# A change to a kernel

A Trainium2 kernel in Tile for eight cores. Each change is traced through the code before it is run; then its result is given, and at the end why.

## The inputs

From the reference program:

~~~python
kernel_name = 'mk_conv_attn_hybrid_d2_conv_nchw128_38bfab'
~~~

The reference program's inputs, by name, type and shape, before any split over the cores:

~~~text
x: bfloat16 [32, 128, 32, 32]
L0_conv_gamma: bfloat16 [128]
L0_conv_beta: bfloat16 [128]
L0_conv_w_in: bfloat16 [256, 128]
L0_conv_b_in: bfloat16 [256]
L0_conv_w_ih: bfloat16 [512, 256]
L0_conv_b_ih: bfloat16 [512]
L0_conv_w_hh: bfloat16 [512, 512]
L0_conv_b_hh: bfloat16 [512]
L0_conv_w_out: bfloat16 [128, 512]
L0_conv_b_out: bfloat16 [128]
L1_attn_Wq: bfloat16 [128, 128]
L1_attn_bq: bfloat16 [128]
L1_attn_Wk: bfloat16 [128, 128]
L1_attn_bk: bfloat16 [128]
L1_attn_Wv: bfloat16 [128, 128]
L1_attn_bv: bfloat16 [128]
L1_attn_Wo: bfloat16 [128, 128]
L1_attn_bo: bfloat16 [128]
L1_attn_Ws: bfloat16 [128, 1]
L1_attn_bs: bfloat16 [1]
L1_ffn_gate_w: bfloat16 [64, 128]
L1_ffn_gate_b: bfloat16 [64]
L1_ffn_weight1: bfloat16 [64, 129, 512]
L1_ffn_weight2: bfloat16 [64, 513, 128]
~~~

## The kernel

This version passes the check below. Parts that the changes do not touch are left out, as marked.

~~~python
import numpy as np
import ml_dtypes
from concourse import mybir
import concourse.bass as bass
import concourse.tile as tile
from concourse.kernels.custom_comms.mesh import tile_mesh_allgather_device, tile_mesh_alltoall_device
F32 = mybir.dt.float32
BF = mybir.dt.bfloat16
F16 = mybir.dt.float16
I32 = mybir.dt.int32
AF = mybir.ActivationFunctionType
OP = mybir.AluOpType
AX = mybir.AxisListType
PE = mybir.EngineType.PE
ACT = mybir.EngineType.Activation
NCORES = 8
NB = 4
S = 1024
SEG = 16
L = S // SEG
WU = 36
NCOL = SEG * NB
GR = 8
CC = GR * NCOL
SW = 32
SWU = 96
NIT = 13
NEG = -1.0e30
CLAMP = -1.0e29
DECAY = float(np.exp(np.float32(-0.1)))
GROUPS = [list(range(8))]
ORD = [(0, 0), (1, 1), (1, 0), (0, 2), (1, 2), (2, 0), (0, 1), (0, 3),
       (1, 3), (2, 2), (2, 1), (2, 3), (3, 0), (3, 1), (3, 3), (3, 2)]
LAST = {m: [o for o in ORD if o[0] == m][-1] for m in range(4)}
def input_shard_spec():
    c8 = ("core_a", "core_b", "hbm")
    return {"x": (c8, None, None, None),
            "L1_ffn_weight1": (c8, None, None),
            "L1_ffn_weight2": (c8, None, None)}
def _consts():
# ... lines 41 to 56 left out
    perm = np.zeros((3, 128, 128), np.float32)
    dmask = np.zeros((128, 32), np.float32)
    idx = {}
    for b in range(NB):
        for w in range(32):
            idx[(b, w)] = b * 32 + w
    for (b, w), p in idx.items():
        dmask[p, w] = 1.0
        for j in range(3):
            if w - 1 - j >= 0:
                perm[j, idx[(b, w - 1 - j)], p] = 1.0
    return g, np.concatenate([m0, m1, m2], axis=1), grow.reshape(128, 256), perm, dmask
def kernel(tc, ins, outs):
    nc = tc.nc
    out = outs[0]
    g_np, mask_np, grow_np, perm_np, dmask_np = _consts()
    g_t = nc.inline_tensor(g_np, name="cst_g")
    mask_t = nc.inline_tensor(mask_np.astype(ml_dtypes.bfloat16), name="cst_mask")
    grow_t = nc.inline_tensor(grow_np.astype(ml_dtypes.bfloat16), name="cst_grow")
    perm_t = nc.inline_tensor(perm_np, name="cst_perm")
    dmask_t = nc.inline_tensor(dmask_np, name="cst_dmask")
    id_bf_t = nc.inline_tensor(np.eye(128, dtype=ml_dtypes.bfloat16), name="cst_idb")
    id_h_t = nc.inline_tensor(np.eye(128, dtype=np.float16), name="cst_idh")
    with tc.sbuf_pool(name="keep", bufs=1) as kp:
        _body(tc, nc, ins, out, kp, g_t, mask_t, grow_t, id_bf_t, id_h_t, perm_t, dmask_t)
def _col(ap):
    return ap.rearrange("(p o) -> p o", o=1)
def _rowv(ap):
    return ap.rearrange("(o f) -> o f", o=1)
def _body(tc, nc, ins, out, kp, g_t, mask_t, grow_t, id_bf_t, id_h_t, perm_t, dmask_t):
    V, A, G, T = nc.vector, nc.scalar, nc.gpsimd, nc.tensor
    X = kp.tile([128, NB, S], BF, name="X")
# ... lines 89 to 91 left out
    idb = kp.tile([128, 128], BF, name="idb")
    idh = kp.tile([128, 128], F16, name="idh")
    nc.scalar.dma_start(out=idb[:], in_=id_bf_t[:, :])
    nc.scalar.dma_start(out=idh[:], in_=id_h_t[:, :])
    def colv(name, key=None):
        t = kp.tile([128, 1], F32, name=name + "_c")
        nc.gpsimd.dma_start(out=t[:], in_=_col(ins[key or name]))
        return t
    gamma, beta = colv("L0_conv_gamma"), colv("L0_conv_beta")
    bq, bk = colv("L1_attn_bq"), colv("L1_attn_bk")
    bob_r = kp.tile([2, 128], BF, name="bob_r")
    nc.gpsimd.dma_start(out=bob_r[0:1, :], in_=_rowv(ins["L0_conv_b_out"]))
    nc.gpsimd.dma_start(out=bob_r[1:2, :], in_=_rowv(ins["L1_attn_bo"]))
    WsB = kp.tile([128, 128], F32, name="WsB")
    wsum = kp.tile([128, 1], F32, name="wsum")
    bs_c = kp.tile([128, 1], F32, name="bs_c")
    perm = kp.tile([128, 3, 128], F32, name="perm")
    nc.gpsimd.dma_start(out=perm[:], in_=perm_t[:, :, :].rearrange("j p q -> p j q"))
    dmask = kp.tile([128, 32], F32, name="dmask")
    nc.gpsimd.dma_start(out=dmask[:], in_=dmask_t[:, :])
    b_in = kp.tile([128, 2], F32, name="b_in")
    nc.gpsimd.dma_start(out=b_in[:], in_=ins["L0_conv_b_in"].rearrange("(m p) -> p m", p=128))
    bh2 = kp.tile([128, 2, 4], F32, name="bh2")
    nc.gpsimd.dma_start(out=bh2[:, 0, :], in_=ins["L0_conv_b_ih"].rearrange("(m p) -> p m", p=128))
    nc.gpsimd.dma_start(out=bh2[:, 1, :], in_=ins["L0_conv_b_hh"].rearrange("(m p) -> p m", p=128))
    bh = kp.tile([128, 4], F32, name="bh")
    V.tensor_tensor(bh[:], bh2[:, 0, :], bh2[:, 1, :], OP.add)
    ws_r = kp.tile([1, 129], BF, name="ws_r")
    nc.gpsimd.dma_start(out=ws_r[:, 0:128], in_=ins["L1_attn_Ws"].rearrange("p o -> o p"))
    nc.gpsimd.dma_start(out=ws_r[:, 128:129], in_=_col(ins["L1_attn_bs"]))
    bv_c = kp.tile([128, 1], BF, name="bv_c")
    nc.gpsimd.dma_start(out=bv_c[:], in_=_col(ins["L1_attn_bv"]))
    Wq = kp.tile([128, 128], BF, name="Wq")
    Wk = kp.tile([128, 128], BF, name="Wk")
    nc.gpsimd.dma_start(out=Wq[:], in_=ins["L1_attn_Wq"][:, :])
    nc.gpsimd.dma_start(out=Wk[:], in_=ins["L1_attn_Wk"][:, :])
    maskc = kp.tile([128, 640], BF, name="maskc")
    nc.gpsimd.dma_start(out=maskc[:], in_=mask_t[:, :])
    grow0 = kp.tile([128, 8, 32], BF, name="grow0")
    nc.gpsimd.dma_start(out=grow0[:], in_=grow_t[:, :].rearrange("p (n s) -> p n s", s=32))
    bqs = kp.tile([128, 1], F32, name="bqs")
    V.tensor_scalar(bqs[:], bq[:], float(1.0 / np.sqrt(128.0)), None, OP.mult)
    ones_bf = kp.tile([128, 128], BF, name="ones_bf")
    V.memset(ones_bf[:], 1.0)
    inv128 = kp.tile([128, 128], BF, name="inv128")
    V.memset(inv128[:], 1.0 / 128.0)
    WinT = kp.tile([128, 256], BF, name="WinT")
    WihT = kp.tile([128, 2, 512], BF, name="WihT")
    WhhT = kp.tile([128, 4, 512], BF, name="WhhT")
    WoutT = kp.tile([128, 4, 128], BF, name="WoutT")
    gwz = kp.tile([128, 2, 128], BF, name="gwz")
    Wvo = kp.tile([128, 128], F16, name="Wvo")
    bvo = kp.tile([1, 128], BF, name="bvo")
    b1T = kp.tile([128, 4, 8], F32, name="b1T")
    b2T = kp.tile([128, 8], F32, name="b2T")
    Acoef = kp.tile([128, NB], F32, name="Acoef")
    Bcoef = kp.tile([128, NB], F32, name="Bcoef")
    with tc.sbuf_pool(name="hd", bufs=1) as hp, tc.psum_pool(name="hps", bufs=1) as pp:
        Gm = hp.tile([128, 128], F32, name="Gm")
        nc.scalar.dma_start(out=Gm[:], in_=g_t[:, :])
        w_hh = hp.tile([128, 4, 512], BF, name="w_hh")
        nc.scalar.dma_start(out=w_hh[:], in_=ins["L0_conv_w_hh"].rearrange("(m p) k -> p m k", p=128))
        w_ih = hp.tile([128, 4, 256], BF, name="w_ih")
        nc.scalar.dma_start(out=w_ih[:], in_=ins["L0_conv_w_ih"].rearrange("(m p) k -> p m k", p=128))
        w_in = hp.tile([128, 2, 128], BF, name="w_in")
        nc.scalar.dma_start(out=w_in[:], in_=ins["L0_conv_w_in"].rearrange("(m p) k -> p m k", p=128))
        w_out = hp.tile([128, 512], BF, name="w_out")
        nc.scalar.dma_start(out=w_out[:], in_=ins["L0_conv_w_out"][:, :])
        Wv = hp.tile([128, 128], BF, name="Wv")
        nc.scalar.dma_start(out=Wv[:], in_=ins["L1_attn_Wv"][:, :])
        Wo = hp.tile([128, 128], BF, name="Wo")
        nc.scalar.dma_start(out=Wo[:], in_=ins["L1_attn_Wo"][:, :])
        gw = hp.tile([64, 128], BF, name="gw")
        nc.scalar.dma_start(out=gw[:], in_=ins["L1_ffn_gate_w"][:, :])
        b1r = hp.tile([8, 512], BF, name="b1r")
        nc.scalar.dma_start(out=b1r[:], in_=ins["L1_ffn_weight1"][:, 128, :])
        b2r = hp.tile([8, 128], BF, name="b2r")
        nc.scalar.dma_start(out=b2r[:], in_=ins["L1_ffn_weight2"][:, 512, :])
        st = hp.tile([128, NB, 2, 6], F32, name="st")
        mv = hp.tile([128, NB, 2], F32, name="mv")
        q2 = hp.tile([128, NB, 2], F32, name="q2")
# ... lines 173 to 180 left out
        gps = pp.tile([128, NB, 2], F32, name="gps")
        T.matmul(gps[:].rearrange("p a b -> p (a b)"), lhsT=Gm[:], rhs=q2[:].rearrange("p a b -> p (a b)"), start=True, stop=True)
        gs = hp.tile([128, NB, 2], F32, name="gs")
        V.tensor_copy(gs[:], gps[:])
        tmp = hp.tile([128, NB], F32, name="tmp")
        r = hp.tile([128, NB], F32, name="r")
        epsc = kp.tile([128, 1], F32, name="epsc")
# ... lines 188 to 192 left out
        dm = hp.tile([128, NB], F32, name="dm")
        V.tensor_tensor(dm[:], m_, gs[:, :, 0], OP.subtract)
        V.tensor_tensor(dm[:], dm[:], r[:], OP.mult)
        e2 = hp.tile([128, NB], F32, name="e2")
        V.tensor_tensor(e2[:], v_, r[:], OP.mult)
        V.tensor_tensor(e2[:], e2[:], r[:], OP.mult)
        t2 = hp.tile([128, NB], F32, name="t2")
        V.tensor_tensor(t2[:], dm[:], dm[:], OP.mult)
        V.tensor_tensor(e2[:], e2[:], t2[:], OP.add)
        mine = hp.tile([128, 2], F32, name="mine")
        every = hp.tile([128, 8, 2], F32, name="every")
# ... lines 204 to 209 left out
        bnst = hp.tile([128, 2], F32, name="bnst")
        V.tensor_reduce(bnst[:], every[:].rearrange("p r f -> p f r"), AX.X, OP.add)
        V.tensor_scalar(bnst[:], bnst[:], 1.0 / 32.0, None, OP.mult)
        bv2 = hp.tile([128, 1], F32, name="bv2")
# ... lines 214 to 220 left out
        c0 = hp.tile([128, 1], F32, name="c0")
# ... lines 222 to 224 left out
        ptp = [pp.tile([128, 8, 128], BF, name=f"ptp{i}") for i in range(2)]
# ... lines 226 to 244 left out
        wsp = pp.tile([128, 129], F32, name="wsp")
        T.matmul(wsp[:], lhsT=ones_bf[0:1, 0:128], rhs=ws_r[:], start=True, stop=True)
        V.tensor_copy(WsB[:], wsp[:, 0:128])
        V.tensor_copy(bs_c[:], wsp[:, 128:129])
        V.tensor_reduce(wsum[:], WsB[:], AX.X, OP.add)
        wvt = hp.tile([128, 128], BF, name="wvt")
        pt = pp.tile([128, 8, 128], BF, name="ptx")
# ... lines 252 to 262 left out
        pvo = pp.tile([128, 2, 128], F32, name="pvo")
# ... lines 264 to 267 left out
    NT = NB * 8
    L16 = kp.tile([128, NB, S], F16, name="L16")
    QT = kp.tile([128, NB, S], F16, name="QT")
    KT = kp.tile([128, NB, S], F16, name="KT")
    TT = kp.tile([128, NT, 128], F32, name="TT")
    W1 = kp.tile([128, 8, 512], BF, name="W1")
    nc.gpsimd.dma_start(out=W1[:], in_=ins["L1_ffn_weight1"][:, 0:128, :].rearrange("e d h -> d e h"))
    W2 = kp.tile([128, 8, 4, 128], BF, name="W2")
    for j in range(4):
        nc.gpsimd.dma_start(out=W2[:, :, j, :], in_=ins["L1_ffn_weight2"][:, j * 128:(j + 1) * 128, :].rearrange("e p o -> p e o"))
    MV = kp.tile([128, 32, 2], F32, name="MV")
    RS = kp.tile([128, 32], F32, name="RS")
    NMR = kp.tile([128, 32], F32, name="NMR")
    CW = kp.tile([128, 32], F32, name="CW")
    SCALE = float(1.0 / np.sqrt(128.0))
    def seg_view(ap):
        return ap.rearrange("p b t -> p (b t)").rearrange("p (q t) -> p t q", t=L)
    def rsqrt_newton(dst, src, n, pool):
        v = pool.tile([128, n], F32, name="nw_v")
        y = pool.tile([128, n], F32, name="nw_y")
        a = pool.tile([128, n], F32, name="nw_a")
        V.tensor_scalar(v[:], src, 1e-5, None, OP.add)
        V.tensor_single_scalar(y[:].bitcast(I32), v[:].bitcast(I32), 1, OP.logical_shift_right)
        V.tensor_scalar(y[:].bitcast(I32), y[:].bitcast(I32), -1.0, float(0x5F3759DF), OP.mult, OP.add)
        for i in range(3):
            V.tensor_tensor(a[:], y[:], y[:], OP.mult)
            V.scalar_tensor_tensor(a[:], a[:], -0.5, v[:], OP.mult, OP.mult)
            V.scalar_tensor_tensor(dst if i == 2 else y[:], a[:], 1.5, y[:], OP.add, OP.mult)
    NS = WU + L
    with tc.sbuf_pool(name="rn", bufs=1) as rp:
        Hb = rp.tile([128, 4, NB, S], F16, name="Hb")
        inp = rp.tile([128, 2, L, NCOL], F16, name="inp")
        biasT = rp.tile([128, 4, 512], F32, name="biasT")
        for m in range(4):
            V.tensor_copy(biasT[:, m, :], bh[:, m:m + 1].to_broadcast([128, 512]))
        hz = rp.tile([128, 4, NB, SEG], F16, name="hz")
        G.memset(hz[:], 0.0)
        with tc.psum_pool(name="xgp", bufs=1) as xp, tc.psum_pool(name="wps", bufs=2) as wp, \
                tc.psum_pool(name="tpp", bufs=1) as tpp, tc.sbuf_pool(name="cw", bufs=2) as cw, \
                tc.sbuf_pool(name="hwp", bufs=6) as hwp:
            xb = [xp.tile([128, 512], F32, name=f"xb{i}") for i in range(5)]
            bank = {}
# ... lines 310 to 312 left out
            for c in range(NS // 2):
# ... lines 314 to 317 left out
                for mm in range(4):
                    bank[(mm, c)] = (xb[cur_bank[mm]], (c - start_of[mm]) * 2 * NCOL, c == start_of[mm])
            st8 = {}
            def grp_xn(g):
                xn = cw.tile([128, GR, NB, SEG], F16, name="xn")
                xv = seg_view(X[:])
                for b in range(NB):
                    G.tensor_scalar(xn[:, :, b, :], xv[:, g * GR:(g + 1) * GR, b * SEG:(b + 1) * SEG],
                                    Acoef[:, b:b + 1], Bcoef[:, b:b + 1], OP.mult, OP.add)
                st8[g] = xn
            def grp_z(g, k):
                zp = wp.tile([128, 512], F32, name="w")
                T.matmul(zp[:], lhsT=WinT[:, k * 128:(k + 1) * 128], rhs=st8[g][:].rearrange("p t b s -> p (t b s)"), start=True, stop=True)
                th = cw.tile([128, 512], F32, name="th")
                A.activation(th[:], zp[:], AF.Tanh, bias=b_in[:, k:k + 1])
                V.scalar_tensor_tensor(inp[:, k, g * GR:(g + 1) * GR, :].rearrange("p t q -> p (t q)"), zp[:], b_in[:, k:k + 1], th[:], OP.add, OP.subtract)
            def refill(c):
                for m in range(4):
                    bt, _, fresh = bank[(m, c)]
                    if fresh:
                        V.tensor_copy(bt[:], biasT[:, m, :])
            def xg(c, i):
                m, k = (c + 1 + i // 2) % 4, i % 2
                bt, col, _ = bank[(m, c)]
                t = (2 * c - WU) % L
                T.matmul(bt[:, col:col + 2 * NCOL], lhsT=WihT[:, k, m * 128:(m + 1) * 128],
                         rhs=inp[:, k, t:t + 2, :].rearrange("p t q -> p (t q)"), start=False, stop=False, skip_group_check=True)
            ln = {}
            def ln_mm(i):
                if i % 4 == 0:
                    ln["o"] = wp.tile([128, 512], F32, name="w")
                o = ln["o"][:, (i % 4) * 128:(i % 4 + 1) * 128]
                T.matmul(o, lhsT=X[:].rearrange("p b t -> p (b t)")[:, i::32], rhs=idb[:], start=(i % 4 == 0), stop=False, skip_group_check=True)
                T.matmul(o, lhsT=ones_bf[0:1, 0:128], rhs=bob_r[0:1, :], start=False, stop=False, skip_group_check=True)
                for k in range(4):
                    T.matmul(o, lhsT=Hb[:, k].rearrange("p b t -> p (b t)")[:, i::32], rhs=WoutT[:, k, :], start=False, stop=(k == 3), skip_group_check=True)
            def ln_stat(g):
                o = ln["o"]
                ln["ot"] = o
                for u in range(4):
                    i = g * 4 + u
                    sb = cw.tile([128, 6], F32, name="sb")
                    V.bn_stats(sb[:], o[:, u * 128:(u + 1) * 128])
                    V.bn_aggr(MV[:, i, :], sb[:])
                sl = slice(g * 4, g * 4 + 4)
                rsqrt_newton(RS[:, sl], MV[:, sl, 1], 4, cw)
                V.scalar_tensor_tensor(NMR[:, sl], MV[:, sl, 0], -1.0, RS[:, sl], OP.mult, OP.mult)
                for u in range(4):
                    i = g * 4 + u
                    jk = cw.tile([128, 128], F32, name="jk")
                    V.tensor_tensor_reduce(jk[:], o[:, u * 128:(u + 1) * 128], WsB[:], 1.0, 0.0, OP.mult, OP.add, CW[:, i:i + 1])
            def ln_l(g):
                o = ln["ot"]
                lt = cw.tile([128, 4, 128], F16, name="lt")
                for u in range(4):
                    i = g * 4 + u
                    A.activation(lt[:, u, :], o[:, u * 128:(u + 1) * 128], AF.Identity, bias=NMR[:, i:i + 1], scale=RS[:, i:i + 1])
                ln["lt"] = lt
            def ln_tr(g):
                pt = tpp.tile([128, 4, 128], F16, name="pt")
                for u in range(4):
                    T.transpose(pt[:, u, :], ln["lt"][:, u, :], idh[:])
                lv = L16[:].rearrange("p b (w t) -> p t (b w)", t=32)
                V.tensor_copy(lv[:, g * 4:(g + 1) * 4, :], pt[:])
            need = {}
            order = [(L - WU) // GR + j for j in range((WU + GR - 1) // GR + 1)]
            order = [g % 8 for g in range((L - WU) // GR, (L - WU) // GR + 8)]
            first = GR - (L - WU) % GR
            with tc.manual_schedule(engines={PE, ACT}):
                for j in range(2):
                    grp_xn(order[j])
                    grp_z(order[j], 0)
                    grp_z(order[j], 1)
                for x in xb:
                    T.matmul(x[:], lhsT=idh[:], rhs=idh[:, 0:1].to_broadcast([128, 512]), start=True, stop=False, skip_group_check=True)
                refill(0)
                for i in range(8):
                    xg(0, i)
                hprev = None
                for n in range(NS):
                    t = n - WU
                    c = n // 2
                    hw = hwp.tile([128, 4, NB, SEG], F16, name="hw") if t != -1 else hz
                    for (m, k) in ORD:
# ... lines 402 to 406 left out
                        if LAST[m] == (m, k):
                            if t == -1:
                                A.activation(hz[:, m, :, 1:], ps.rearrange("p (b s) -> p b s", s=SEG)[:, :, 0:SEG - 1], AF.Tanh)
                            else:
                                A.activation(hw[:, m].rearrange("p b s -> p (b s)"), ps, AF.Tanh)
                    hprev = (lambda hw: lambda k: hw[:, k].rearrange("p b s -> p (b s)"))(hw)
                    if t >= 0:
                        G.tensor_copy(Hb[:].rearrange("p k b t -> p (k b t)").rearrange("p (x t) -> p t x", t=L)[:, t, :],
                                      hw[:].rearrange("p k b s -> p (k b s)"))
# ... lines 416 to 420 left out
                    for j in range(2, 8):
                        at = first + (j - 1) * GR - 12
                        if n == at:
                            grp_xn(order[j])
                        if n in (at + 2, at + 4):
                            grp_z(order[j], (n - at - 2) // 2)
                    if t >= 33:
                        i = t - 33
                        ln_mm(i)
                        if i % 4 == 3:
                            ln_stat(i // 4)
                        if i >= 6 and i % 4 == 2:
                            ln_l(i // 4 - 1)
                        if i >= 8 and i % 4 == 0:
                            ln_tr(i // 4 - 2)
                ln_mm(31)
                ln_stat(7)
                ln_tr(6)
                ln_l(7)
                ln_tr(7)
        with tc.psum_pool(name="qps", bufs=3) as wp, tc.psum_pool(name="pps", bufs=1) as pp, tc.sbuf_pool(name="sp", bufs=1) as sp:
            cwin = sp.tile([128, 128], F32, name="cwin")
            cm = cwin[:, SWU:]
            V.scalar_tensor_tensor(cm, MV[:, :, 0], wsum[:], CW[:], OP.mult, OP.subtract)
            V.tensor_tensor(cm, cm, RS[:], OP.mult)
            V.tensor_scalar(cm, cm, -1.0, bs_c[:], OP.mult, OP.add)
            cp = pp.tile([128, 3, 32], F32, name="cp")
            for j in range(3):
                T.matmul(cp[:, 2 - j, :], lhsT=perm[:, j, :], rhs=cm, start=(j == 0), stop=True, skip_group_check=True)
            V.tensor_copy(cwin[:, 0:SWU], cp[:].rearrange("p j t -> p (j t)"))
            keep = sp.tile([128, 129], F32, name="keepm")
            V.memset(keep[:], DECAY)
            V.memset(keep[:, 0:1], 0.0)
            mem = sp.tile([128, 128], F32, name="mem")
            for it in range(NIT):
                V.tensor_tensor_scan(mem[:], keep[:, 0:128], cwin[:], 0.0, OP.mult, OP.add)
                if it < NIT - 1:
                    V.tensor_scalar(keep[:, 1:129], mem[:], 1.0, DECAY, OP.is_lt, OP.mult)
            ind = sp.tile([128, 32], BF, name="ind")
            V.tensor_scalar(ind[:], mem[:, SWU:], 1.0, None, OP.is_ge)
            indall = kp.tile([128, 8, 32], BF, name="indall")
            with tc.collective(replica_groups=GROUPS, shared_outs=[indall[:]], sems=1) as cc:
                (recv,) = cc.sems
                inc = cc.remote_dma_broadcast_einops(indall[:], ind[:], remote_sem=recv, repeat="R p f -> S p R f")
                cc.wait_inc(recv, inc, acquire=[indall[:]])
            for b in range(NB):
                for h in range(2):
                    sl = slice(h * 512, (h + 1) * 512)
                    qp = wp.tile([128, 512], F32, name="w")
                    T.matmul(qp[:], lhsT=Wq[:], rhs=L16[:, b, sl], start=True, stop=True)
                    A.activation(QT[:, b, sl], qp[:], AF.Identity, bias=bqs[:], scale=SCALE)
                    qp = wp.tile([128, 512], F32, name="w")
                    T.matmul(qp[:], lhsT=Wk[:], rhs=L16[:, b, sl], start=True, stop=True)
                    A.activation(KT[:, b, sl], qp[:], AF.Identity, bias=bk[:])
            for b in range(NB):
                for h in range(2):
                    op = wp.tile([128, 512], F32, name="w")
                    for u in range(4):
                        n = h * 4 + u
                        o = op[:, u * 128:(u + 1) * 128]
                        T.matmul(o, lhsT=X[:, b, n * 128:(n + 1) * 128], rhs=idb[:], start=(u == 0), stop=False, skip_group_check=True)
                        T.matmul(o, lhsT=ones_bf[0:2, 0:128], rhs=bob_r[:], start=False, stop=False, skip_group_check=True)
                        for k in range(4):
                            T.matmul(o, lhsT=Hb[:, k, b, n * 128:(n + 1) * 128], rhs=WoutT[:, k, :],
                                     start=False, stop=(k == 3), skip_group_check=True)
                    A.activation(TT[:, b * 8 + h * 4:b * 8 + h * 4 + 4, :].rearrange("p n c -> p (n c)"), op[:], AF.Copy)
    with tc.sbuf_pool(name="tl", bufs=1) as tp:
        with tc.psum_pool(name="tps", bufs=3) as wp, tc.psum_pool(name="tpt", bufs=2) as wt, tc.psum_pool(name="tpo", bufs=2) as wo, \
                tc.sbuf_pool(name="aw", bufs=3) as aw, tc.sbuf_pool(name="a1", bufs=1) as a1:
            KG = a1.tile([128, NB, 32], F16, name="KG")
            LG = a1.tile([128, NB, 32], F16, name="LG")
# ... lines 492 to 497 left out
            Vt = a1.tile([128, NT, 128], F16, name="Vt")
            VG = a1.tile([32, NB, 128], F16, name="VG")
            for b in range(NB):
                for h in range(2):
                    vp = wp.tile([128, 512], F32, name="w")
# ... lines 503 to 507 left out
                vp = wp.tile([128, 512], F32, name="w")
# ... lines 509 to 511 left out
            isum = a1.tile([128, 32], F32, name="isum")
            V.tensor_reduce(isum[:], indall[:].rearrange("p r t -> p t r"), AX.X, OP.add)
            iex = a1.tile([128, 32, 32], BF, name="iex")
            V.tensor_tensor(iex[:], isum[:].unsqueeze(1).to_broadcast([128, 32, 32]),
                            dmask[:].unsqueeze(2).to_broadcast([128, 32, 32]), OP.mult)
            brow = a1.tile([128, S], BF, name="brow")
            for hf in range(2):
                cp = wp.tile([128, 512], F32, name="w")
                T.matmul(cp[:], lhsT=ones_bf[:], rhs=iex[:, hf * 16:(hf + 1) * 16, :].rearrange("p g t -> p (g t)"), start=True, stop=True)
                V.tensor_scalar(brow[:, hf * 512:(hf + 1) * 512], cp[:], 0.5, NEG, OP.is_lt, OP.mult)
            Mn = a1.tile([128, 8, 288], BF, name="Mn")
            bb8 = brow[:].rearrange("p (n k) -> p n k", k=128)
# ... lines 524 to 530 left out
            for n in range(8):
                for b in range(NB):
# ... lines 533 to 536 left out
                    sp = wp.tile([128, 512], F32, name="w")
                    T.matmul(sp[:, c0:256], lhsT=qt, rhs=KT[:, b, (n + 1 - nk) * 128:(n + 1) * 128], start=True, stop=False, skip_group_check=True)
                    T.matmul(sp[:, 256:288], lhsT=qt, rhs=KG[:, b, :], start=False, stop=True, skip_group_check=True)
                    sc = aw.tile([128, 288], F32, name="sc")
                    ml = aw.tile([128, 1], F32, name="ml")
                    V.tensor_tensor_reduce(sc[:, c0:], sp[:, c0:288], Mn[:, n, c0:], 1.0, CLAMP, OP.add, OP.max, ml[:])
                    nm = aw.tile([128, 1], F32, name="nm")
                    G.tensor_scalar(nm[:], ml[:], -1.0, None, OP.mult)
                    p = aw.tile([128, 288], F16, name="p")
                    ls = aw.tile([128, 1], F32, name="ls")
                    A.activation(p[:, c0:], sc[:, c0:], AF.Exp, bias=nm[:], accum_out=ls[:])
                    ptp = wt.tile([128, 3, 128], F16, name="wt")
# ... lines 549 to 551 left out
                    pt = aw.tile([128, 3, 128], F16, name="pt")
                    A.activation(pt[:, 2 - nk:2, :], ptp[:, 2 - nk:2, :], AF.Copy)
                    V.tensor_copy(pt[0:32, 2, :], ptp[0:32, 2, :])
                    op = wo.tile([128, 512], F32, name="wo")
# ... lines 556 to 558 left out
                    rl = aw.tile([128, 1], F32, name="rl")
# ... lines 560 to 562 left out
        with tc.sbuf_pool(name="f1", bufs=1) as f1, tc.sbuf_pool(name="fw", bufs=2) as fw:
            UT = f1.tile([128, NB, S], F16, name="UT")
            UK = f1.tile([128, NT, 128], F16, name="UK")
            E = [f1.tile([128, S], F32, name=f"E{p}") for p in range(2)]
            Sel = [f1.tile([128, S], F16, name=f"Sel{p}") for p in range(2)]
            SelT = [f1.tile([128, 8, 128], F16, name=f"SelT{p}") for p in range(2)]
            rs = [f1.tile([128, 1], F32, name=f"rs{p}") for p in range(2)]
            with tc.psum_pool(name="fps", bufs=3) as wp, tc.psum_pool(name="lgp", bufs=1) as lgp:
                for b in range(NB):
                    mv = fw.tile([128, 8, 2], F32, name="mv")
                    r2 = fw.tile([128, 8], F32, name="r2")
                    n2 = fw.tile([128, 8], F32, name="n2")
                    for n in range(8):
                        sb = fw.tile([128, 6], F32, name="sb")
# ... lines 577 to 582 left out
                    tp8 = wp.tile([128, 8, 128], F16, name="wt")
# ... lines 584 to 586 left out
                for p in range(2):
                    lg = lgp.tile([128, S], F32, name="lg")
# ... lines 589 to 592 left out
                    m8 = fw.tile([128, 8], F32, name="m8")
                    V.max(m8[:], lg[:])
                    nm = fw.tile([128, 1], F32, name="nm")
                    V.tensor_scalar(nm[:], m8[:, 0:1], -1.0, None, OP.mult)
                    sm = fw.tile([128, 1], F32, name="sm")
                    A.activation(E[p][:], lg[:], AF.Exp, bias=nm[:], accum_out=sm[:])
                    V.reciprocal(rs[p][:], sm[:])
                    e8 = fw.tile([128, 8], F32, name="e8")
                    V.max(e8[:], E[p][:])
                    R = fw.tile([128, S], F32, name="R")
                    V.match_replace(R[:], e8[:], E[p][:], 0.0)
                    V.tensor_tensor(Sel[p][:], E[p][:], R[:], OP.subtract)
                    dg = fw.tile([128, 128], F16, name="dg")
                    V.tensor_scalar(dg[:], idh[:], rs[p][:], None, OP.mult)
                    for h in range(2):
                        sp = wp.tile([128, 512], F32, name="w")
# ... lines 609 to 612 left out
            with tc.psum_pool(name="mps", bufs=1) as mp_, tc.psum_pool(name="mp2", bufs=1) as wp:
                pl = mp_.tile([128, NB, 64], F32, name="pl")
# ... lines 615 to 618 left out
                PL = f1.tile([128, 8, 8, NB], F16, name="PL")
                V.tensor_copy(PL[:].rearrange("p o e b -> p b (o e)"), pl[:])
                PX = kp.tile([128, 8, 32], F16, name="PX")
                tile_mesh_alltoall_device(tc, PX[:], PL[:].rearrange("p o e b -> p o (e b)"), replica_groups=GROUPS)
                PXv = PX[:].rearrange("p r (e b) -> p r e b", b=NB)
                HG = f1.tile([128, 4, 8, 32], F16, name="HG")
                hp = mp_.tile([128, 4, 8, 32], F32, name="hp")
# ... lines 626 to 629 left out
                hb = f1.tile([128, 4, 8, 32], F32, name="hb")
# ... lines 631 to 633 left out
                op = mp_.tile([128, 8, 32], F32, name="op")
# ... lines 635 to 638 left out
                OE = f1.tile([128, 8, 8, NB], F16, name="OE")
                V.tensor_tensor(OE[:].rearrange("p r e b -> p e r b"), op[:].rearrange("p e (r b) -> p e r b", b=NB),
                                b2T[:].unsqueeze(2).unsqueeze(3).to_broadcast([128, 8, 8, NB]), OP.add)
                OX = kp.tile([128, 8, 32], F16, name="OX")
                tile_mesh_alltoall_device(tc, OX[:], OE[:].rearrange("p r e b -> p r (e b)"), replica_groups=GROUPS)
                OT = f1.tile([128, NB, 64], F16, name="OT")
                V.tensor_copy(OT[:], OX[:].rearrange("p o (e b) -> p b (o e)", b=NB))
                OZ = f1.tile([128, NB, 128], F16, name="OZ")
                G.memset(OZ[:], 0.0)
                FO = f1.tile([128, NB, S], BF, name="FO")
                for p in range(2):
                    tpx = wp.tile([128, 128], F16, name="wt")
# ... lines 651 to 654 left out
                    for bb in range(2):
                        b = 2 * p + bb
                        for h in range(2):
                            fp = wp.tile([128, 512], F32, name="w")
# ... lines 659 to 662 left out
                            y = fw.tile([128, 4, 128], BF, name="y")
                            i0 = b * 8 + h * 4
                            V.tensor_tensor(y[:], fp[:].rearrange("p (n c) -> p n c", c=128), TT[:, i0:i0 + 4, :], OP.add)
                            yt = wp.tile([128, 4, 128], BF, name="yt")
# ... lines 667 to 669 left out
                ag = nc.dram_tensor("ag_out", [8 * 128, NB * S], BF)
                sd_ = nc.dram_tensor("ag_in", [128, NB * S], BF)
# ... lines 672 to 679 left out
~~~

## The check

Each version is built for the chip and then run in the instruction-level simulator with its race detector on. The run must end, and the outputs must be finite and agree with the reference within bounds. A version can fail by a data race, a semaphore race, a deadlock, NaN or inf, wrong values, a read of memory that it has not written, or a refusal by the build. The simulator fills memory that was never written with NaN and refuses most reads of bytes that still belong to an earlier tile. Tile gives a tile its slot at its first write; tiles of one tag take their slots in the order in which the code first writes them, while other ready work may be reordered; a deadlock over slots is found when the kernel is built.

## Change 1, to the kernel above

~~~diff
--- before.py
+++ after.py
@@ -22,7 +22,6 @@
 NCOL = SEG * NB
 GR = 8
 CC = GR * NCOL
-SW = 32
 SWU = 96
 NIT = 13
 NEG = -1.0e30
@@ -54,17 +53,15 @@
                 grow[:, n, gi] = 0.0
         if n > 1:
             grow[:, n, 16:19] = 0.0
-    perm = np.zeros((3, 128, 128), np.float32)
-    dmask = np.zeros((128, 32), np.float32)
-    idx = {}
+    perm = np.zeros((128, 6, 64), np.float32)
+    dmask = np.zeros((64, 16), np.float32)
     for b in range(NB):
-        for w in range(32):
-            idx[(b, w)] = b * 32 + w
-    for (b, w), p in idx.items():
-        dmask[p, w] = 1.0
-        for j in range(3):
-            if w - 1 - j >= 0:
-                perm[j, idx[(b, w - 1 - j)], p] = 1.0
+        for sg in range(SEG):
+            dmask[b * SEG + sg, sg] = 1.0
+            for j in range(3):
+                for par in range(2):
+                    if sg - j >= 0:
+                        perm[par * 64 + b * SEG + sg - j, j * 2 + par, b * SEG + sg] = 1.0
     return g, np.concatenate([m0, m1, m2], axis=1), grow.reshape(128, 256), perm, dmask
 def kernel(tc, ins, outs):
     nc = tc.nc
@@ -102,12 +99,15 @@
     bob_r = kp.tile([2, 128], BF, name="bob_r")
     nc.gpsimd.dma_start(out=bob_r[0:1, :], in_=_rowv(ins["L0_conv_b_out"]))
     nc.gpsimd.dma_start(out=bob_r[1:2, :], in_=_rowv(ins["L1_attn_bo"]))
+    bo_r = kp.tile([1, 128], BF, name="bo_r")
+    nc.gpsimd.dma_start(out=bo_r[:], in_=_rowv(ins["L1_attn_bo"]))
+    boB = kp.tile([128, 128], F32, name="boB")
     WsB = kp.tile([128, 128], F32, name="WsB")
     wsum = kp.tile([128, 1], F32, name="wsum")
     bs_c = kp.tile([128, 1], F32, name="bs_c")
-    perm = kp.tile([128, 3, 128], F32, name="perm")
-    nc.gpsimd.dma_start(out=perm[:], in_=perm_t[:, :, :].rearrange("j p q -> p j q"))
-    dmask = kp.tile([128, 32], F32, name="dmask")
+    perm = kp.tile([128, 6, 64], F32, name="perm")
+    nc.gpsimd.dma_start(out=perm[:], in_=perm_t[:, :, :])
+    dmask = kp.tile([64, 16], F32, name="dmask")
     nc.gpsimd.dma_start(out=dmask[:], in_=dmask_t[:, :])
     b_in = kp.tile([128, 2], F32, name="b_in")
     nc.gpsimd.dma_start(out=b_in[:], in_=ins["L0_conv_b_in"].rearrange("(m p) -> p m", p=128))
@@ -245,6 +245,9 @@
         wsp = pp.tile([128, 129], F32, name="wsp")
         T.matmul(wsp[:], lhsT=ones_bf[0:1, 0:128], rhs=ws_r[:], start=True, stop=True)
         V.tensor_copy(WsB[:], wsp[:, 0:128])
+        wsp2 = pp.tile([128, 128], F32, name="wsp2")
+        T.matmul(wsp2[:], lhsT=ones_bf[0:1, 0:128], rhs=bo_r[:], start=True, stop=True)
+        V.tensor_copy(boB[:], wsp2[:])
         V.tensor_copy(bs_c[:], wsp[:, 128:129])
         V.tensor_reduce(wsum[:], WsB[:], AX.X, OP.add)
         wvt = hp.tile([128, 128], BF, name="wvt")
@@ -275,6 +278,7 @@
     W2 = kp.tile([128, 8, 4, 128], BF, name="W2")
     for j in range(4):
         nc.gpsimd.dma_start(out=W2[:, :, j, :], in_=ins["L1_ffn_weight2"][:, j * 128:(j + 1) * 128, :].rearrange("e p o -> p e o"))
+    ttd = nc.dram_tensor("tt_scratch", [NB * S, 128], F32)
     MV = kp.tile([128, 32, 2], F32, name="MV")
     RS = kp.tile([128, 32], F32, name="RS")
     NMR = kp.tile([128, 32], F32, name="NMR")
@@ -295,14 +299,14 @@
             V.scalar_tensor_tensor(dst if i == 2 else y[:], a[:], 1.5, y[:], OP.add, OP.mult)
     NS = WU + L
     with tc.sbuf_pool(name="rn", bufs=1) as rp:
-        Hb = rp.tile([128, 4, NB, S], F16, name="Hb")
+        H = rp.tile([128, 4, L, NCOL], F16, name="H")
         inp = rp.tile([128, 2, L, NCOL], F16, name="inp")
         biasT = rp.tile([128, 4, 512], F32, name="biasT")
         for m in range(4):
             V.tensor_copy(biasT[:, m, :], bh[:, m:m + 1].to_broadcast([128, 512]))
         hz = rp.tile([128, 4, NB, SEG], F16, name="hz")
         G.memset(hz[:], 0.0)
-        with tc.psum_pool(name="xgp", bufs=1) as xp, tc.psum_pool(name="wps", bufs=2) as wp, \
+        with tc.psum_pool(name="xgp", bufs=1) as xp, tc.psum_pool(name="wps", bufs=1) as wp, \
                 tc.psum_pool(name="tpp", bufs=1) as tpp, tc.sbuf_pool(name="cw", bufs=2) as cw, \
                 tc.sbuf_pool(name="hwp", bufs=6) as hwp:
             xb = [xp.tile([128, 512], F32, name=f"xb{i}") for i in range(5)]
@@ -317,20 +321,27 @@
                     start_of[m] = c
                 for mm in range(4):
                     bank[(mm, c)] = (xb[cur_bank[mm]], (c - start_of[mm]) * 2 * NCOL, c == start_of[mm])
-            st8 = {}
+            xns, ths = {}, {}
+            zb = wp.tile([128, 4, 128], F32, name="zb")
+            ob = wp.tile([128, 4, 128], F32, name="ob")
+            order = [(2 * c - WU) % L for c in range(L // 2)]
             def grp_xn(g):
-                xn = cw.tile([128, GR, NB, SEG], F16, name="xn")
+                xn = cw.tile([128, GR, NB, SEG], F16, name="xn", bufs=3)
                 xv = seg_view(X[:])
                 for b in range(NB):
                     G.tensor_scalar(xn[:, :, b, :], xv[:, g * GR:(g + 1) * GR, b * SEG:(b + 1) * SEG],
                                     Acoef[:, b:b + 1], Bcoef[:, b:b + 1], OP.mult, OP.add)
-                st8[g] = xn
-            def grp_z(g, k):
-                zp = wp.tile([128, 512], F32, name="w")
-                T.matmul(zp[:], lhsT=WinT[:, k * 128:(k + 1) * 128], rhs=st8[g][:].rearrange("p t b s -> p (t b s)"), start=True, stop=True)
-                th = cw.tile([128, 512], F32, name="th")
-                A.activation(th[:], zp[:], AF.Tanh, bias=b_in[:, k:k + 1])
-                V.scalar_tensor_tensor(inp[:, k, g * GR:(g + 1) * GR, :].rearrange("p t q -> p (t q)"), zp[:], b_in[:, k:k + 1], th[:], OP.add, OP.subtract)
+                xns[g] = xn
+            def z_mm(c, k):
+                t = order[c]
+                T.matmul(zb[:, (2 * c + k) % 4, :], lhsT=WinT[:, k * 128:(k + 1) * 128],
+                         rhs=xns[t // GR][:, t % GR:t % GR + 2].rearrange("p t b s -> p (t b s)"), start=True, stop=True, skip_group_check=True)
+            def z_act(c, k):
+                t = order[c]
+                z = zb[:, (2 * c + k) % 4, :]
+                th = cw.tile([128, 128], F32, name="th", bufs=3)
+                A.activation(th[:], z, AF.Tanh, bias=b_in[:, k:k + 1])
+                V.scalar_tensor_tensor(inp[:, k, t:t + 2, :].rearrange("p t q -> p (t q)"), z, b_in[:, k:k + 1], th[:], OP.add, OP.subtract)
             def refill(c):
                 for m in range(4):
                     bt, _, fresh = bank[(m, c)]
@@ -343,51 +354,70 @@
                 T.matmul(bt[:, col:col + 2 * NCOL], lhsT=WihT[:, k, m * 128:(m + 1) * 128],
                          rhs=inp[:, k, t:t + 2, :].rearrange("p t q -> p (t q)"), start=False, stop=False, skip_group_check=True)
             ln = {}
-            def ln_mm(i):
-                if i % 4 == 0:
-                    ln["o"] = wp.tile([128, 512], F32, name="w")
-                o = ln["o"][:, (i % 4) * 128:(i % 4 + 1) * 128]
-                T.matmul(o, lhsT=X[:].rearrange("p b t -> p (b t)")[:, i::32], rhs=idb[:], start=(i % 4 == 0), stop=False, skip_group_check=True)
-                T.matmul(o, lhsT=ones_bf[0:1, 0:128], rhs=bob_r[0:1, :], start=False, stop=False, skip_group_check=True)
-                for k in range(4):
-                    T.matmul(o, lhsT=Hb[:, k].rearrange("p b t -> p (b t)")[:, i::32], rhs=WoutT[:, k, :], start=False, stop=(k == 3), skip_group_check=True)
-            def ln_stat(g):
-                o = ln["o"]
-                ln["ot"] = o
-                for u in range(4):
-                    i = g * 4 + u
-                    sb = cw.tile([128, 6], F32, name="sb")
-                    V.bn_stats(sb[:], o[:, u * 128:(u + 1) * 128])
-                    V.bn_aggr(MV[:, i, :], sb[:])
+            XT = X[:].rearrange("p b (s t) -> p t (b s)", t=L)
+            def ln_x(j):
+                xp_ = cw.tile([128, 2, NCOL], BF, name="xq", bufs=3)
+                G.tensor_copy(xp_[:], XT[:, 2 * j:2 * j + 2, :])
+                ln[("x", j)] = xp_
+            def ln_mm(j, part):
+                o = ob[:, j % 4, :]
+                hv = lambda k: H[:, k, 2 * j:2 * j + 2, :].rearrange("p t q -> p (t q)")
+                if part == 0:
+                    T.matmul(o, lhsT=ln[("x", j)][:].rearrange("p t q -> p (t q)"), rhs=idb[:], start=True, stop=False, skip_group_check=True)
+                    T.matmul(o, lhsT=ones_bf[0:1, 0:128], rhs=bob_r[0:1, :], start=False, stop=False, skip_group_check=True)
+                    T.matmul(o, lhsT=hv(0), rhs=WoutT[:, 0, :], start=False, stop=False, skip_group_check=True)
+                else:
+                    for k in range(1, 4):
+                        T.matmul(o, lhsT=hv(k), rhs=WoutT[:, k, :], start=False, stop=(k == 3), skip_group_check=True)
+            def ln_cp(j):
+                g = j // 4
+                if j % 4 == 0:
+                    ln[g] = cw.tile([128, 4, 128], F32, name="tq", bufs=3)
+                tq = ln[g][:, j % 4, :]
+                A.activation(tq, ob[:, j % 4, :], AF.Copy)
+                sb = cw.tile([128, 6], F32, name="sb")
+                V.bn_stats(sb[:], tq)
+                V.bn_aggr(MV[:, j, :], sb[:])
+                jk = cw.tile([128, 128], F32, name="jk")
+                V.tensor_tensor_reduce(jk[:], tq, WsB[:], 1.0, 0.0, OP.mult, OP.add, CW[:, j:j + 1])
+            def ln_l(g):
                 sl = slice(g * 4, g * 4 + 4)
                 rsqrt_newton(RS[:, sl], MV[:, sl, 1], 4, cw)
                 V.scalar_tensor_tensor(NMR[:, sl], MV[:, sl, 0], -1.0, RS[:, sl], OP.mult, OP.mult)
-                for u in range(4):
-                    i = g * 4 + u
-                    jk = cw.tile([128, 128], F32, name="jk")
-                    V.tensor_tensor_reduce(jk[:], o[:, u * 128:(u + 1) * 128], WsB[:], 1.0, 0.0, OP.mult, OP.add, CW[:, i:i + 1])
-            def ln_l(g):
-                o = ln["ot"]
                 lt = cw.tile([128, 4, 128], F16, name="lt")
                 for u in range(4):
                     i = g * 4 + u
-                    A.activation(lt[:, u, :], o[:, u * 128:(u + 1) * 128], AF.Identity, bias=NMR[:, i:i + 1], scale=RS[:, i:i + 1])
-                ln["lt"] = lt
+                    G.tensor_scalar(lt[:, u, :], ln[g][:, u, :], RS[:, i:i + 1], NMR[:, i:i + 1], OP.mult, OP.add)
+                ln[("l", g)] = lt
+                G.tensor_tensor(ln[g][:], ln[g][:], boB[:].unsqueeze(1).to_broadcast([128, 4, 128]), OP.add)
+                tv = ttd[:, :].rearrange("(q t) c -> q t c", t=L)
+                for par in range(2):
+                    nc.sync.dma_start(out=tv[:, g * 8 + par:g * 8 + 8:2, :], in_=ln[g][par * 64:par * 64 + 64, :, :])
             def ln_tr(g):
                 pt = tpp.tile([128, 4, 128], F16, name="pt")
                 for u in range(4):
-                    T.transpose(pt[:, u, :], ln["lt"][:, u, :], idh[:])
-                lv = L16[:].rearrange("p b (w t) -> p t (b w)", t=32)
-                V.tensor_copy(lv[:, g * 4:(g + 1) * 4, :], pt[:])
-            need = {}
-            order = [(L - WU) // GR + j for j in range((WU + GR - 1) // GR + 1)]
-            order = [g % 8 for g in range((L - WU) // GR, (L - WU) // GR + 8)]
-            first = GR - (L - WU) % GR
+                    T.transpose(pt[:, u, :], ln[("l", g)][:, u, :], idh[:])
+                V.tensor_copy(seg_view(L16[:])[:, g * 8:g * 8 + 8, :], pt[:].rearrange("p u (r q) -> p (u r) q", r=2))
+            def ln_work(t):
+                j = (t - 2) // 2
+                if t >= 0 and t % 2 == 0 and t // 2 < 32:
+                    ln_x(t // 2)
+                if t >= 2 and j < 32:
+                    ln_mm(j, t % 2)
+                if t >= 4 and t % 2 == 0 and j - 1 < 32:
+                    ln_cp(j - 1)
+                if t >= 11 and (t - 11) % 8 == 0 and (t - 11) // 8 < 8:
+                    ln_l((t - 11) // 8)
+                if t >= 16 and t % 8 == 0 and t // 8 - 2 < 8:
+                    ln_tr(t // 8 - 2)
             with tc.manual_schedule(engines={PE, ACT}):
-                for j in range(2):
-                    grp_xn(order[j])
-                    grp_z(order[j], 0)
-                    grp_z(order[j], 1)
+                gorder = [(((L - WU) // GR) + j) % 8 for j in range(8)]
+                grp_xn(gorder[0])
+                grp_xn(gorder[1])
+                for c in range(3):
+                    for k in range(2):
+                        z_mm(c, k)
+                        z_act(c, k)
                 for x in xb:
                     T.matmul(x[:], lhsT=idh[:], rhs=idh[:, 0:1].to_broadcast([128, 512]), start=True, stop=False, skip_group_check=True)
                 refill(0)
@@ -397,7 +427,7 @@
                 for n in range(NS):
                     t = n - WU
                     c = n // 2
-                    hw = hwp.tile([128, 4, NB, SEG], F16, name="hw") if t != -1 else hz
+                    hw = hwp.tile([128, 4, NCOL], F16, name="hw") if t < -1 else None
                     for (m, k) in ORD:
                         bt, col, _ = bank[(m, c)]
                         ps = bt[:, col + (n % 2) * NCOL:col + (n % 2 + 1) * NCOL]
@@ -407,62 +437,59 @@
                         if LAST[m] == (m, k):
                             if t == -1:
                                 A.activation(hz[:, m, :, 1:], ps.rearrange("p (b s) -> p b s", s=SEG)[:, :, 0:SEG - 1], AF.Tanh)
+                            elif t < 0:
+                                A.activation(hw[:, m, :], ps, AF.Tanh)
                             else:
-                                A.activation(hw[:, m].rearrange("p b s -> p (b s)"), ps, AF.Tanh)
-                    hprev = (lambda hw: lambda k: hw[:, k].rearrange("p b s -> p (b s)"))(hw)
-                    if t >= 0:
-                        G.tensor_copy(Hb[:].rearrange("p k b t -> p (k b t)").rearrange("p (x t) -> p t x", t=L)[:, t, :],
-                                      hw[:].rearrange("p k b s -> p (k b s)"))
+                                A.activation(H[:, m, t, :], ps, AF.Tanh)
+                    if t < -1:
+                        hprev = (lambda hw: lambda k: hw[:, k, :])(hw)
+                    elif t == -1:
+                        hprev = lambda k: hz[:, k].rearrange("p b s -> p (b s)")
+                    else:
+                        hprev = (lambda t: lambda k: H[:, k, t, :])(t)
                     if c + 1 < NS // 2:
                         if n % 2 == 0:
                             refill(c + 1)
                         for i in range(4):
                             xg(c + 1, (n % 2) * 4 + i)
-                    for j in range(2, 8):
-                        at = first + (j - 1) * GR - 12
-                        if n == at:
-                            grp_xn(order[j])
-                        if n in (at + 2, at + 4):
-                            grp_z(order[j], (n - at - 2) // 2)
-                    if t >= 33:
-                        i = t - 33
-                        ln_mm(i)
-                        if i % 4 == 3:
-                            ln_stat(i // 4)
-                        if i >= 6 and i % 4 == 2:
-                            ln_l(i // 4 - 1)
-                        if i >= 8 and i % 4 == 0:
-                            ln_tr(i // 4 - 2)
-                ln_mm(31)
-                ln_stat(7)
-                ln_tr(6)
-                ln_l(7)
-                ln_tr(7)
+                    if n % 8 == 0 and n // 8 + 2 < 8:
+                        grp_xn(gorder[n // 8 + 2])
+                    if n > 0 and (n - 1) // 2 + 3 < L // 2:
+                        z_act((n - 1) // 2 + 3, (n - 1) % 2)
+                    if c + 3 < L // 2:
+                        z_mm(c + 3, n % 2)
+                    ln_work(t)
+                for t in range(L, L + 17):
+                    ln_work(t)
         with tc.psum_pool(name="qps", bufs=3) as wp, tc.psum_pool(name="pps", bufs=1) as pp, tc.sbuf_pool(name="sp", bufs=1) as sp:
-            cwin = sp.tile([128, 128], F32, name="cwin")
-            cm = cwin[:, SWU:]
-            V.scalar_tensor_tensor(cm, MV[:, :, 0], wsum[:], CW[:], OP.mult, OP.subtract)
-            V.tensor_tensor(cm, cm, RS[:], OP.mult)
-            V.tensor_scalar(cm, cm, -1.0, bs_c[:], OP.mult, OP.add)
-            cp = pp.tile([128, 3, 32], F32, name="cp")
+            cm = sp.tile([128, 32], F32, name="cm")
+            V.scalar_tensor_tensor(cm[:], MV[:, :, 0], wsum[:], CW[:], OP.mult, OP.subtract)
+            V.tensor_tensor(cm[:], cm[:], RS[:], OP.mult)
+            V.tensor_scalar(cm[:], cm[:], -1.0, bs_c[:], OP.mult, OP.add)
+            cp = pp.tile([64, 3, 32, 2], F32, name="cp")
             for j in range(3):
-                T.matmul(cp[:, 2 - j, :], lhsT=perm[:, j, :], rhs=cm, start=(j == 0), stop=True, skip_group_check=True)
-            V.tensor_copy(cwin[:, 0:SWU], cp[:].rearrange("p j t -> p (j t)"))
-            keep = sp.tile([128, 129], F32, name="keepm")
+                for par in range(2):
+                    T.matmul(cp[:, 2 - j, :, par], lhsT=perm[:, j * 2 + par, :], rhs=cm[:], start=(j + par == 0), stop=True, skip_group_check=True)
+            NW = SWU + L
+            cwin = sp.tile([64, NW], F32, name="cwin")
+            V.tensor_copy(cwin[:], cp[:].rearrange("p j t r -> p (j t r)")[:, 3 * L - NW:])
+            keep = sp.tile([64, NW + 1], F32, name="keepm")
             V.memset(keep[:], DECAY)
             V.memset(keep[:, 0:1], 0.0)
-            mem = sp.tile([128, 128], F32, name="mem")
+            mem = sp.tile([64, NW], F32, name="mem")
             for it in range(NIT):
-                V.tensor_tensor_scan(mem[:], keep[:, 0:128], cwin[:], 0.0, OP.mult, OP.add)
+                V.tensor_tensor_scan(mem[:], keep[:, 0:NW], cwin[:], 0.0, OP.mult, OP.add)
                 if it < NIT - 1:
-                    V.tensor_scalar(keep[:, 1:129], mem[:], 1.0, DECAY, OP.is_lt, OP.mult)
-            ind = sp.tile([128, 32], BF, name="ind")
+                    V.tensor_scalar(keep[:, 1:NW + 1], mem[:], 1.0, DECAY, OP.is_lt, OP.mult)
+            ind = sp.tile([64, L], BF, name="ind")
             V.tensor_scalar(ind[:], mem[:, SWU:], 1.0, None, OP.is_ge)
-            indall = kp.tile([128, 8, 32], BF, name="indall")
+            indall = kp.tile([64, 8, L], BF, name="indall")
             with tc.collective(replica_groups=GROUPS, shared_outs=[indall[:]], sems=1) as cc:
                 (recv,) = cc.sems
                 inc = cc.remote_dma_broadcast_einops(indall[:], ind[:], remote_sem=recv, repeat="R p f -> S p R f")
                 cc.wait_inc(recv, inc, acquire=[indall[:]])
+            for b in range(NB):
+                nc.sync.dma_start(out=TT[:, b * 8:(b + 1) * 8, :], in_=ttd[b * S:(b + 1) * S, :].rearrange("(n p) c -> p n c", p=128))
             for b in range(NB):
                 for h in range(2):
                     sl = slice(h * 512, (h + 1) * 512)
@@ -472,18 +499,6 @@
                     qp = wp.tile([128, 512], F32, name="w")
                     T.matmul(qp[:], lhsT=Wk[:], rhs=L16[:, b, sl], start=True, stop=True)
                     A.activation(KT[:, b, sl], qp[:], AF.Identity, bias=bk[:])
-            for b in range(NB):
-                for h in range(2):
-                    op = wp.tile([128, 512], F32, name="w")
-                    for u in range(4):
-                        n = h * 4 + u
-                        o = op[:, u * 128:(u + 1) * 128]
-                        T.matmul(o, lhsT=X[:, b, n * 128:(n + 1) * 128], rhs=idb[:], start=(u == 0), stop=False, skip_group_check=True)
-                        T.matmul(o, lhsT=ones_bf[0:2, 0:128], rhs=bob_r[:], start=False, stop=False, skip_group_check=True)
-                        for k in range(4):
-                            T.matmul(o, lhsT=Hb[:, k, b, n * 128:(n + 1) * 128], rhs=WoutT[:, k, :],
-                                     start=False, stop=(k == 3), skip_group_check=True)
-                    A.activation(TT[:, b * 8 + h * 4:b * 8 + h * 4 + 4, :].rearrange("p n c -> p (n c)"), op[:], AF.Copy)
     with tc.sbuf_pool(name="tl", bufs=1) as tp:
         with tc.psum_pool(name="tps", bufs=3) as wp, tc.psum_pool(name="tpt", bufs=2) as wt, tc.psum_pool(name="tpo", bufs=2) as wo, \
                 tc.sbuf_pool(name="aw", bufs=3) as aw, tc.sbuf_pool(name="a1", bufs=1) as a1:
@@ -509,15 +524,15 @@
                 T.matmul(vp[0:32, 0:128], lhsT=LG[:, b, :], rhs=Wvo[:], start=True, stop=False)
                 T.matmul(vp[0:32, 0:128], lhsT=ones_bf[0:1, 0:32], rhs=bvo[:], start=False, stop=True)
                 V.tensor_copy(VG[:, b, :], vp[0:32, 0:128])
-            isum = a1.tile([128, 32], F32, name="isum")
+            isum = a1.tile([64, L], F32, name="isum")
             V.tensor_reduce(isum[:], indall[:].rearrange("p r t -> p t r"), AX.X, OP.add)
-            iex = a1.tile([128, 32, 32], BF, name="iex")
-            V.tensor_tensor(iex[:], isum[:].unsqueeze(1).to_broadcast([128, 32, 32]),
-                            dmask[:].unsqueeze(2).to_broadcast([128, 32, 32]), OP.mult)
+            iex = a1.tile([64, 16, L], BF, name="iex")
+            V.tensor_tensor(iex[:], isum[:].unsqueeze(1).to_broadcast([64, 16, L]),
+                            dmask[:].unsqueeze(2).to_broadcast([64, 16, L]), OP.mult)
             brow = a1.tile([128, S], BF, name="brow")
             for hf in range(2):
                 cp = wp.tile([128, 512], F32, name="w")
-                T.matmul(cp[:], lhsT=ones_bf[:], rhs=iex[:, hf * 16:(hf + 1) * 16, :].rearrange("p g t -> p (g t)"), start=True, stop=True)
+                T.matmul(cp[:], lhsT=ones_bf[0:64, :], rhs=iex[:, hf * 8:(hf + 1) * 8, :].rearrange("p g t -> p (g t)"), start=True, stop=True)
                 V.tensor_scalar(brow[:, hf * 512:(hf + 1) * 512], cp[:], 0.5, NEG, OP.is_lt, OP.mult)
             Mn = a1.tile([128, 8, 288], BF, name="Mn")
             bb8 = brow[:].rearrange("p (n k) -> p n k", k=128)
~~~

### Trace

1. The hunks in order.
- `SW` is dropped. `perm` becomes [128, 6, 64] and `dmask` [64, 16].
- `bo_r` and `boB` are new in SBUF; `perm` and `dmask` are reshaped to match.
- `wsp2` is a new PSUM tile in the head pool and fills `boB`.
- `ttd` is DRAM scratch [4096, 128] F32.
- `H` [128, 4, L, NCOL] replaces `Hb`. Pool `wps` goes to bufs=1 with tags `zb` and `ob`.
- `z_mm`/`z_act` work in column quarters of `zb`; `xn` and `th` get bufs=3.
- LayerNorm: `ln_x`, `ln_mm`, `ln_cp`, `ln_l`, `ln_tr` use tags `xq`, `tq`, `lt` and DMAs into `ttd`. `ln_work` schedules them.
- The step loop writes `H[:, m, t, :]` directly.
- The scan uses [64, 160]; `ind`/`indall` have 64 partitions; `TT` is loaded from `ttd`, and its matmul block is removed.
- `isum`, `iex` and the `brow` matmul take 64 partitions.

2. PSUM count. The head pool prints `gps`, `ptp0`, `ptp1`, `wsp`, `ptx`, `pvo`; each fits one bank, and `wsp2` makes seven. Lines between them are left out; the printed sum is within eight. The recurrence scope has five `xb`, `zb`, `ob` and `pt`, exactly eight banks. `zb` and `ob` are 4*128*4 = 2048 bytes each. Both counts fit.

3. SBUF. `H` is 4*64*64*2 = 32 KiB, the size of `Hb`. In `cw`, `xn` is 3 KiB, `th` 1.5, `xq` 0.75, `tq` 6, against 2 plus 4 KiB before: about 5 KiB of growth. Printed kept tiles are near 80 KiB, `rn` near 57, `cw` and `hwp` under 20. That is far below 208 KiB.

4. Order of groups. `order[c] = (2c-36)%64` gives 28, 30, 32, ..., 62, 0, ..., 26. `gorder` is 3,4,5,6,7,0,1,2. Group 3 serves c=0,1 (t=28,30) and again c=30,31 (t=24,26), yet it is produced once. Does its tile survive with three buffers? A tile is released only after all its accessors, and slots come from a free pool, so group 3 holds one slot until `z_mm(31)`. The others need to live in two slots. Group 6 is written at n=8; group 4 (c=2..5) has its last `z_mm(5)` at n=5. Group 7 comes at n=16; group 5 (c=6..9) ends at n=13. Group 0 at n=24 follows group 6, ending at n=21. Group 2 at n=40 follows group 0 (c=18..21), ending at n=37. Each request comes after a release in PE order, so no slot cycle forms. This rests on a free pool rather than strict rotation, and the release rule keeps group 3's bytes intact.

5. Supply of `inp`. The prelude makes c=0,1,2. `z_mm(3,0)` is at n=0, `z_mm(3,1)` at n=1; `z_act(3,0)` at n=1, `z_act(3,1)` at n=2. `xg(3,...)` is issued at n=4. The last are `z_mm(31,1)` at n=57 and `z_act(31,1)` at n=58, while `xg(31)` starts at n=60. `xg(32)` reads t=28, written in the prelude. Every pair is written first.

6. `zb` quarters are `(2c+k)%4`. `start=True` clears the has_written bits of the whole bank. Can that break another quarter? Each product is one complete matmul and its data stay, so no. The PE write beside the ACT or Vector read of another quarter is a same-bank pair; the Trainium skill's PSUM page calls overlap a collision, but Tile serializes two engines on one bank within a tensor. The ACT order at each n puts `z_act` after its `z_mm` of the previous n, so no cross wait closes.

7. `ob`. t=2 gives `ln_mm(0,0)`, t=3 `ln_mm(0,1)`, t=4 `ln_mm(1,0)` then `ln_cp(0)`. Group j is finished before j+1 clears the bits, and quarter 0 is read before `ln_mm(4,0)` at t=10. `H` slices 2j, 2j+1 are written at steps before t=2j+2. Tail: `ln_mm(31)` at t=64,65, `ln_cp(31)` at 66, `ln_l(7)` at 67, `ln_tr(7)` at 72; the tail loop reaches 80. Nothing is skipped or doubled.

8. Row layout. `XT` merges b (stride 1024) and s (stride 64, count 16), legal since 16*64=1024. Output partition is par*64+q for both X and H. In `ln_tr`, `(u r)` is t=8g+2u+r, which matches `seg_view(L16)`. The DMA writes `tv[:, g*8+par:g*8+8:2]`, four times from [64,4,128], row q*64+t, that is b*1024+time. The `TT` load uses `(n p)` per b. All agree.

9. `TT` content: X + b_out + H·Wout copied to `tq`, then `boB` added after `lt` is read. The statistics, CW and `lt` must see the value without bo; they are coded before the in-place add, and Tile keeps that write-after-read. `tq` with three slots: g starts at t=8g+4 and its DMAs follow t=8g+11, so g+3 waits only on finished work. Does the `TT` load wait on the `ttd` stores? DMA order on a queue would not suffice; a completion wait is needed. Tile records read-after-write and produces all semaphores; `ttd` rows of the two accesses plainly overlap.

10. `hz` and `hprev`. At n=35, t=-1, `hw` is None and only `hz[:, m, :, 1:]` is written; column 0 keeps the memset. At t=0 `hprev` reads `hz`, later `H[:, k, t, :]`. At t<-1 `hw` is a tile. The reading lines are left out; they take `hprev`.

11. Scan. `cp[:, 2-j, :, par]` holds columns 2jt+par of segment sg-j. One `start` clears the bank and the other five land on clear bits of disjoint columns, so they overwrite. All 192 columns are written; the last 160 (from 32) give 96 of history plus 64. `keep` is 161 wide. The window grows from 128 to 160 with NIT still 13: might resets not settle? Each trip fixes at least one further reset; a late miss would have to change the flag ORed over cores and batches. No printed line bounds the number of resets, so a small risk stays open.

12. `_consts` is partly left out, but the new `perm` and `dmask` lines are in the diff. `dmask[b*16+sg, sg]` times `isum` gives column sg*64+t; `iex[:, hf*8:(hf+1)*8]` is 8*64=512 columns, with lhsT `ones_bf[0:64, :]`. Shapes match. The broadcast moves [64,64] into [64,8,64] with the same pattern letters, and the bytes are as before.

13. Engines. GpSimd touches only SBUF in `ln_x`, `ln_l` and `grp_xn`; the PSUM reads are ACT's and Vector's. `wsp2` is written before `boB` is copied.

14. Forecast: a pass. The riskiest new access is the late read of `xns[3]` at c=30,31, closed by `xns[g] = xn` with a release after the last accessor. Next are the DRAM round trip through `ttd`, closed by tracked dependence, and the unchanged NIT, which could only give wrong values.

Verdict before the run: it passes the check (chance of passing: 82 in 100).

### Result

The version passed the check.

## Why change 1 passed

A near version read memory that it had not written, or went out of bounds:

~~~text
concourse.bass_interp.WorkerFailure: Worker process crashed during simulation: 1 (exit code 1), 2 (exit code 1), 3 (exit code 1), 4 (exit code 1), 5 (exit code 1), 6 (exit code 1), 7 (exit code 1), 8 (exit code 1)
Worker 1 raised RuntimeError: Attempt to read data for sbuf tensor inp_361 (id: 79) accessed memory that's uninitialized
(The other workers' errors are in this exception's `raised`, and on stderr.)
~~~

From that version to this one:

~~~diff
--- before.py
+++ after.py
@@ -100,4 +100,7 @@
     nc.gpsimd.dma_start(out=bob_r[0:1, :], in_=_rowv(ins["L0_conv_b_out"]))
     nc.gpsimd.dma_start(out=bob_r[1:2, :], in_=_rowv(ins["L1_attn_bo"]))
+    bo_r = kp.tile([1, 128], BF, name="bo_r")
+    nc.gpsimd.dma_start(out=bo_r[:], in_=_rowv(ins["L1_attn_bo"]))
+    boB = kp.tile([128, 128], F32, name="boB")
     WsB = kp.tile([128, 128], F32, name="WsB")
     wsum = kp.tile([128, 1], F32, name="wsum")
@@ -243,4 +246,7 @@
         T.matmul(wsp[:], lhsT=ones_bf[0:1, 0:128], rhs=ws_r[:], start=True, stop=True)
         V.tensor_copy(WsB[:], wsp[:, 0:128])
+        wsp2 = pp.tile([128, 128], F32, name="wsp2")
+        T.matmul(wsp2[:], lhsT=ones_bf[0:1, 0:128], rhs=bo_r[:], start=True, stop=True)
+        V.tensor_copy(boB[:], wsp2[:])
         V.tensor_copy(bs_c[:], wsp[:, 128:129])
         V.tensor_reduce(wsum[:], WsB[:], AX.X, OP.add)
@@ -384,4 +390,5 @@
                     G.tensor_scalar(lt[:, u, :], ln[g][:, u, :], RS[:, i:i + 1], NMR[:, i:i + 1], OP.mult, OP.add)
                 ln[("l", g)] = lt
+                G.tensor_tensor(ln[g][:], ln[g][:], boB[:].unsqueeze(1).to_broadcast([128, 4, 128]), OP.add)
                 tv = ttd[:, :].rearrange("(q t) c -> q t c", t=L)
                 for par in range(2):
@@ -408,5 +415,5 @@
                 grp_xn(gorder[0])
                 grp_xn(gorder[1])
-                for c in range(2):
+                for c in range(3):
                     for k in range(2):
                         z_mm(c, k)
@@ -448,8 +455,8 @@
                     if n % 8 == 0 and n // 8 + 2 < 8:
                         grp_xn(gorder[n // 8 + 2])
-                    if n > 0 and (n - 1) // 2 + 2 < L // 2:
-                        z_act((n - 1) // 2 + 2, (n - 1) % 2)
-                    if c + 2 < L // 2:
-                        z_mm(c + 2, n % 2)
+                    if n > 0 and (n - 1) // 2 + 3 < L // 2:
+                        z_act((n - 1) // 2 + 3, (n - 1) % 2)
+                    if c + 3 < L // 2:
+                        z_mm(c + 3, n % 2)
                     ln_work(t)
                 for t in range(L, L + 17):
~~~

The place most easily broken is the supply of `inp`. In the body of step n, `xg(c + 1, (n % 2) * 4 + i)` stands before `z_act`, and a read depends only on writes already traced.

Pair c is first read at n=2c-2, where `k = i % 2` makes the calls with i=1 and i=3 read half k=1. With the prelude `for c in range(3)` and `z_act((n - 1) // 2 + 3, (n - 1) % 2)`, that half is written at n=2c-4, two steps earlier: `z_act(3,1)` at n=2 against `xg(3,1)` at n=4. The prelude supplies pairs 0, 1 and 2.

The near version had `range(2)` and an offset of 2, so half k=1 of pair c is written at n=2c-2, the same step and after the reads. At n=2, `xg(2,1)` reads `inp[:, 1, 32:34, :]`, which `z_act(2,1)` fills further down that body. The message says that `inp_361` "accessed memory that's uninitialized". It names the tensor but not the instruction. `xg` is the only printed reader of `inp`, and in traced order `xg(2,1)` is its first read of a half not yet written.

The deciding rule, write before read in traced order, comes from the code and the message. The `boB` lines, also added, only supply `bo` to the residual and do not touch `inp`. How the near version's output would compare without them is not run.

On a chip. No chip run of this version is shown, and a pass in the simulator leaves that open.

The trace in hindsight. The forecast was right. Step 5 decided it: `z_act(3,1)` at n=2, `xg(3)` from n=4, last `z_act(31,1)` at n=58 against n=60, all confirmed on recount. Step 14 ranks `xns[3]` as riskiest, while the near failure lay in the `inp` lead of step 5.

The result settles, for these inputs, step 11's open doubt about 13 iterations over 160 columns, and shows that the `xn` slots of step 4 build and that the `ttd` round trip of step 9 raises no race. Step 2 rested on left-out head lines, step 10 on the left-out readers of `hprev`, and step 4 on the assumption of a free slot pool.

To carry over. When a producer in a software-pipelined unrolled loop is split into smaller pieces, compute for each half the step of its write and of its first read, and where they fall in the same step compare their order inside the body.
